# A change to a kernel

A Trainium2 kernel in raw Bass. Each change is traced through the code before it is run; then its result is given, and at the end why.

## The inputs

From the reference program:

~~~python
kernel_name = 'mk_dlrm_tower_d1_rec_r8_bd6c0c'
~~~

The reference program's inputs, by name, type and shape:

~~~text
dense_ctx: float32 [2048, 16]
ids: int32 [2048, 40]
tbl_0: float32 [1250, 32]
tbl_1: float32 [125000, 32]
tbl_2: float32 [125000, 32]
tbl_3: float32 [1000, 32]
tbl_4: float32 [1250, 32]
tbl_5: float32 [12500, 32]
tbl_6: float32 [12500, 32]
tbl_7: float32 [12500, 32]
tbl_8: float32 [1250, 32]
tbl_9: float32 [1250, 32]
tbl_10: float32 [12500, 32]
tbl_11: float32 [125000, 32]
tbl_12: float32 [1250, 32]
tbl_13: float32 [1000, 32]
tbl_14: float32 [1250, 32]
tbl_15: float32 [1250, 32]
tbl_16: float32 [125000, 32]
tbl_17: float32 [1000, 32]
tbl_18: float32 [1250, 32]
tbl_19: float32 [12500, 32]
tbl_20: float32 [12500, 32]
tbl_21: float32 [1000, 32]
tbl_22: float32 [12500, 32]
tbl_23: float32 [12500, 32]
tbl_24: float32 [1000, 32]
tbl_25: float32 [1250, 32]
tbl_26: float32 [1000, 32]
tbl_27: float32 [12500, 32]
tbl_28: float32 [12500, 32]
tbl_29: float32 [1250, 32]
tbl_30: float32 [12500, 32]
tbl_31: float32 [1000, 32]
tbl_32: float32 [125000, 32]
tbl_33: float32 [1250, 32]
tbl_34: float32 [1000, 32]
tbl_35: float32 [1000, 32]
tbl_36: float32 [1250, 32]
tbl_37: float32 [1250, 32]
tbl_38: float32 [1250, 32]
tbl_39: float32 [1000, 32]
W_top1: float32 [796, 512]
b_top1: float32 [512]
W_top2: float32 [512, 256]
b_top2: float32 [256]
W_top3: float32 [256, 1]
L0_rec_W: float32 [780, 32, 32]
~~~

## The kernel

This version passes the check below. Lines that stand in the diff are not repeated here, as marked.

~~~python
from contextlib import ExitStack
import numpy as np
import concourse.bass as bass
from concourse import mybir
B, F, D = 2048, 40, 32
P = 128
NB = 256
G = B // NB
T = NB // P
FC = P // D
C = F // FC
PARTS = 4
NCTX = 16
N1, N2 = 512, 256
M1, M2 = N1 // P, N2 // P
UNITS = [(ci, cj) for cj in range(C) for ci in range(cj + 1)]
NU = len(UNITS)
START = [c * (c + 1) // 2 for c in range(C + 1)]
UPB = 8
NZ = (NU + 1 + UPB - 1) // UPB
SLOTS = 5
SPLITS = 5
TILES = 2 * C + FC * (NU - C)
# ... lines 24 to 33 stand in the diff
    full = u - cj
    return 2 * cj + q if ci == cj else 2 * C + FC * full + q
def split_of(u):
    return tile_of(u, 0) // (FC * SU)
def fields_of(u, q, s):
    ci, cj = UNITS[u]
    if ci == cj:
        return FC * cj + (s + 1 + q) % FC, FC * cj + s
    return FC * ci + q, FC * cj + s
# ... lines 43 to 56 stand in the diff
        def ps(name, shape, dt):
# ... lines 58 to 75 stand in the diff
        ctx_t = sb("ctx_t", [P, NB], F32)
        w1_s = sb("w1_s", [P, NZ, N1], F32)
        w2_s = sb("w2_s", [P, M1, N2], F32)
        w3_s = sb("w3_s", [P, M2], F32)
        b1_s = sb("b1_s", [P, M1], F32)
        b2_s = sb("b2_s", [P, M2], F32)
        h1 = sb("h1", [P, M1, NB], F32)
        h2 = sb("h2", [P, M2, NB], F32)
        y_s = sb("y_s", [1, NB], F32)
# ... lines 85 to 93 stand in the diff
        gathered = [sem(f"gathered{s}") for s in range(SLOTS)]
# ... lines 95 to 107 stand in the diff
        y_ready = sem("y_ready")
        multiplied = sem("multiplied")
        reduced = sem("reduced")
        ctx_added = sem("ctx_added")
        z_copied = sem("z_copied")
        ctx_loaded = sem("ctx_loaded")
# ... lines 114 to 120 stand in the diff
                pool.wait_ge(ids_ready[c], g * 16 + 16)
                if not first or c >= SLOTS:
                    pool.wait_ge(transposed, g * C + (c - SLOTS + 1))
                pool.sem_inc(chunk_begun, 1)
                for t in range(T):
                    for f in range(FC):
                        k = t * FC + f
                        pool.indirect_dma_start(
                            out=rows[:, slot, t, f * D:(f + 1) * D], out_offset=None,
                            in_=tables[FC * c + f],
                            in_offset=bass.IndirectOffsetOnAxis(ap=idx[:, c, k:k + 1], axis=0),
                        ).then_inc(gathered[slot], 16)
        def gathered_value(g, c):
            per = 16 * T * FC
            return g * (per * C // SLOTS) + per * (c // SLOTS + 1)
        @block.gpsimd
        def _(pool):
            gather_group(pool, 0, True)
            with pool.Fori(1, G) as g:
                gather_group(pool, g, False)
        @block.sync
# ... lines 142 to 155 stand in the diff
                sp.wait_ge(gathered[c % SLOTS], gathered_value(g, c))
                sp.dma_start(idx[:, c, :], ids[:, bass.ds(g + 1, 1), c, :].rearrange("p a k -> p (a k)")).then_inc(ids_ready[c], 16)
            def load_ctx(g):
                sp.dma_start(ctx_t[0:NCTX, :], ctx[:, bass.ds(g * NB, NB)]).then_inc(ctx_loaded, 16)
# ... lines 160 to 178 stand in the diff
            sp.dma_start(w3_s[:, :], w3).then_inc(mlp_weights, 16)
            sp.dma_start(b1_s[:, :], b1).then_inc(mlp_weights, 16)
            sp.dma_start(b2_s[:, :], b2).then_inc(mlp_weights, 16)
            for c in range(C // 2, C):
                reload_ids(0, c)
            with sp.Fori(1, G - 1) as g:
                sp.wait_ge(ctx_added, g)
                load_ctx(g)
                for c in range(C // 2):
                    reload_ids(g, c)
                store_y(g - 1, bank_x_uses(g) + Y_USES)
                for c in range(C // 2, C):
                    reload_ids(g, c)
# ... lines 192 to 222 stand in the diff
            if ci == 0:
                v.wait_ge(stack_ready, g * C + (cj + 1))
            v.wait_ge(y_ready, g * NU + (p + 1))
            if p >= 2:
                v.wait_ge(reduced, g * NU + (p - 1))
            elif p == 0 and not first:
                v.wait_ge(reduced, g * NU)
            nc.vector.tensor_tensor(
# ... lines 231 to 278 stand in the diff
                a.wait_ge(multiplied, g * NU + START[c - SLOTS + 1])
            elif not young:
                a.wait_ge(multiplied, g * NU - NU + START[c + C - SLOTS + 1])
            nc.scalar.activation(x_chunk[:, c % SLOTS, :], p_x[:, 0:NB], ACT.Copy).then_inc(bank_x_read, 1)
            if not young:
# ... lines 284 to 295 stand in the diff
                nc.scalar.activation(h1[:, i, :], p_x[:, 0:NB], ACT.Relu,
                                     bias=b1_s[:, i:i + 1]).then_inc(bank_x_read, 1)
            elif i < M1 + M2:
                m = i - M1
                nc.scalar.activation(h2[:, m, :], p_x[:, 0:NB], ACT.Relu,
                                     bias=b2_s[:, m:m + 1]).then_inc(bank_x_read, 1)
            else:
# ... lines 303 to 340 stand in the diff
            scalar_group(a, G - 1, last=True)
            for i in range(PIECES):
                piece_out(a, G - 1, i, False)
        def transpose_chunk(t, n, c, bank_uses, young):
            t.wait_ge(x_low, n + 1)
            if not (young and c == 0):
                t.wait_ge(stack_ready, n)
# ... lines 348 to 359 stand in the diff
                t.wait_ge(stack_ready, g * C + (cj + 1))
            if first and (p == 0 or split_of(p) > max(split_of(u) for u in range(p))):
                t.wait_ge(s_placed[split_of(p)], N_PLACED)
            if p >= 2:
                t.wait_ge(multiplied, g * NU + (p - 1))
            elif p == 0 and not first:
                t.wait_ge(multiplied, g * NU)
            for q in range(n_tiles(p)):
# ... lines 368 to 383 stand in the diff
            if m == 0 and k >= 2:
                t.wait_ge(z_copied, g * NZ + (k - 1))
            elif p == 0 and not first:
                t.wait_ge(z_copied, g * NZ)
            t.wait_ge(multiplied, g * NU + (p + 1))
            for q in range(n_tiles(p)):
                begin = not any(n_tiles(u) > q for u in range(UPB * k, p))
                end = k < NZ - 1 and not any(n_tiles(u) > q for u in range(p + 1, UPB * (k + 1)))
                last = nc.tensor.matmul(p_z[D * q:D * q + D, k % 2, 0:NB], sel_s[:, m, :],
                                        prod[:, p % 2, q, :], start=begin, stop=end)
            last.then_inc(reduced, 1)
        def add_ctx(t, g):
            t.wait_ge(ctx_loaded, g * 16 + 16)
            for q in range(FC):
                last = nc.tensor.matmul(p_z[D * q:D * q + D, (NZ - 1) % 2, 0:NB], selc_s[:, q, :], ctx_t[:, :],
                                        start=False, stop=True)
            last.then_inc(ctx_added, 1)
        def dense_piece(t, g, i, bank_uses):
            if i == 0:
                t.wait_ge(z_copied, g * NZ + NZ)
            t.wait_ge(bank_x_read, bank_uses)
            if i < M1:
                for k in range(NZ):
                    last = nc.tensor.matmul(p_x[:, 0:NB], w1_s[:, k, i * P:(i + 1) * P], z[:, k, :],
                                            start=k == 0, stop=k == NZ - 1)
            elif i < M1 + M2:
                m = i - M1
                for k in range(M1):
                    last = nc.tensor.matmul(p_x[:, 0:NB], w2_s[:, k, m * P:(m + 1) * P], h1[:, k, :],
                                            start=k == 0, stop=k == M1 - 1)
            else:
                for k in range(M2):
                    last = nc.tensor.matmul(p_x[0:1, 0:NB], w3_s[:, k:k + 1], h2[:, k, :],
                                            start=k == 0, stop=k == M2 - 1)
            last.then_inc(piece_done, 1)
# ... lines 419 to 430 stand in the diff
                interact(t, g, p, first)
            reduce(t, g, NU - 2, first)
            reduce(t, g, NU - 1, first)
            add_ctx(t, g)
# ... lines 435 to 446 stand in the diff
            t.wait_ge(mlp_weights, 16 * 5)
            with t.Fori(1, G - 1) as g:
                tensor_group(t, g)
            uses = tensor_group(t, G - 1, last=True)
            for i in range(PIECES):
                dense_piece(t, G - 1, i, uses + i)
def _layouts():
    pair_of = {}
    for i in range(F):
        for j in range(i + 1, F):
            pair_of[i, j] = pair_of[j, i] = len(pair_of) // 2
    tile_pairs = np.zeros((TILES, FC), np.int64)
    z_pair = np.full(NZ * P, -1, np.int64)
    seen = set()
    for u in range(NU):
        for q in range(n_tiles(u)):
            for s in range(FC):
                pair = pair_of[fields_of(u, q, s)]
                tile_pairs[tile_of(u, q), s] = pair
                if pair not in seen:
                    seen.add(pair)
                    z_pair[(u // UPB) * P + D * q + FC * (u % UPB) + s] = pair
    for r in range(NCTX):
        z_pair[(NU // UPB) * P + D * (r // FC) + FC * (NU % UPB) + r % FC] = F * (F - 1) // 2 + r
    sel = np.zeros((P, UPB, D), np.float32)
    for s in range(FC):
        for m in range(UPB):
            sel[D * s:D * s + D, m, FC * m + s] = 1
# ... lines 475 to 485 stand in the diff
    w = w.reshape(CU, FC, FC, D, D)
    w1 = np.zeros((NZ * P, N1), np.float32)
    w1[z_pair >= 0] = a["W_top1"][z_pair[z_pair >= 0]]
    arrays = {
        "ids_in": ids,
        "ctx_in": a["dense_ctx"].T,
        "w_in": w.transpose(1, 3, 0, 2, 4).reshape(P, CU, P),
        "wt_in": w.transpose(1, 4, 0, 2, 3).reshape(P, CU, P),
        "w1_in": w1.reshape(NZ, P, N1).transpose(1, 0, 2),
        "b1_in": a["b_top1"].reshape(M1, P).T,
        "w2_in": a["W_top2"].reshape(M1, P, N2).transpose(1, 0, 2),
        "b2_in": a["b_top2"].reshape(M2, P).T,
# ... lines 498 to 503 stand in the diff
    arrays = {k: np.ascontiguousarray(v) for k, v in {**arrays, **tables}.items()}
    nc = bacc.Bacc("TRN2", target_bir_lowering=False, num_devices=1)
    aps = {k: nc.dram_tensor(k, v.shape, mybir.dt.from_np(v.dtype), kind="ExternalInput").ap()
# ... lines 507 to 513 stand in the diff
~~~

## The check

Each version is built for the chip and then run in the instruction-level simulator with its race detector on. The run must end, and the outputs must be finite and agree with the reference within bounds. A version can fail by a data race, a semaphore race, a deadlock, NaN or inf, wrong values, a read of memory that it has not written, or a refusal by the build. The simulator fills memory that was never written with NaN and refuses most reads of bytes that still belong to an earlier tile.

## Change 1, to the kernel above

~~~diff
--- before.py
+++ after.py
@@ -24,10 +24,18 @@
 CU = TILES // FC
 SU = CU // SPLITS
 PIECES = M1 + M2 + 1
-F32, BF16, I32, U32 = mybir.dt.float32, mybir.dt.bfloat16, mybir.dt.int32, mybir.dt.uint32
+NS = 16
+EXPONENT = 0x7F800000
+TINY = 2.0 ** -60
+X_EXP, S_EXP = 13, 12
+F32, F16, BF16 = mybir.dt.float32, mybir.dt.float16, mybir.dt.bfloat16
+I32, U32 = mybir.dt.int32, mybir.dt.uint32
+AX = mybir.AxisListType
 ALU, ACT = mybir.AluOpType, mybir.ActivationFunctionType
-LEAD_H, LEAD_R, LEAD_L, LEAD_T = 6, 5, 4, 3
-PIECE_AT = {1: 0, 2: 1, 4: 2, 5: 3, 6: 4, 8: 5, 9: 6}
+LEAD_S, LEAD_L, LEAD_T = 6, 4, 3
+PIECE_AT = {1: 0, 2: 1, 4: 2, 5: 3, 9: 4, 10: 5, 11: 6}
+TURN_AT = {UPB * k + 6: k for k in range(NZ - 1)} | {49: NZ - 1}
+UNDO_AT = {UPB * k + 8 - (k > 0): k for k in range(NZ - 1)} | {50: NZ - 1}
 SPLIT_AT = {-6: 0, -5: 1, 1: 2, 7: 3, 18: 4}
 def tile_of(u, q):
     ci, cj = UNITS[u]
@@ -43,14 +51,21 @@
 def n_tiles(u):
     return 2 if UNITS[u][0] == UNITS[u][1] else FC
 EARLY = sum(START[c] < LEAD_T for c in range(C))
-Y_USES = PIECES + sum(0 <= START[c] - LEAD_T <= max(PIECE_AT) for c in range(C))
-def bank_x_uses(g):
-    return g * (C + PIECES) + (EARLY - PIECES)
 def chunks_at(p, lead):
     own = [(c, False) for c in range(C) if START[c] - lead == p]
     nxt = [(c, True) for c in range(C) if START[c] - lead + NU == p]
     return own + nxt
-def build(nc, ids, ctx, w, wt, w1, b1, w2, b2, w3, sel, selc, eyef, tables, out):
+def bank_x_steps(p, first=False, last=False):
+    steps = [("chunk", c, nxt) for c, nxt in chunks_at(p, LEAD_T) if not (nxt and last)]
+    steps += [("turn", TURN_AT[p], False)] if p in TURN_AT else []
+    steps += [("undo", UNDO_AT[p], False)] if p in UNDO_AT else []
+    steps += [("dense", PIECE_AT[p], False)] if p in PIECE_AT and not first else []
+    return steps
+USES = sum(len(bank_x_steps(p)) for p in range(NU))
+Y_USES = sum(len(bank_x_steps(p)) for p in range(max(PIECE_AT) + 1))
+def bank_x_uses(g):
+    return g * USES + (EARLY - PIECES)
+def build(nc, ids, ctx, w, wt, w1, b1, w2, b2, w3, sel, selc, sel_undo, undo_rows, eyef, tables, out):
     with ExitStack() as stack:
         def sb(name, shape, dt):
             return stack.enter_context(nc.sbuf_tensor(name, shape, dt))
@@ -58,18 +73,30 @@
             return stack.enter_context(nc.psum_tensor(name, shape, dt))
         def sem(name):
             return stack.enter_context(nc.semaphore(name))
-        s_first = sb("s_first", [P, TILES, P], BF16)
-        s_second = sb("s_second", [P, TILES, P], BF16)
-        w_sum = sb("w_sum", [P, SU, P], F32)
-        w_swapped = sb("w_swapped", [P, SU, P], F32)
-        s_h = sb("s_h", [P, 2, SU, P], BF16)
-        s_m = sb("s_m", [P, 2, SU, P], BF16)
-        s_l = sb("s_l", [P, 2, SU, P], BF16)
+        s_parts = sb("s_parts", [P, TILES, P], F16)
+        w_sum = sb("w_sum", [P, CU, P], F32)
+        w_swapped = sb("w_swapped", [P, CU, P], F32)
+        s_h = sb("s_h", [P, 2, SU, P], F16)
+        s_l = sb("s_l", [P, 2, SU, P], F16)
+        w_max = sb("w_max", [P, SPLITS + 1], F32)
+        w_max_all = sb("w_max_all", [1, 3], F32)
+        ones = sb("ones", [1, P], F32)
+        s_power = sb("s_power", [P, 1], F32)
+        s_scale = sb("s_scale", [P, 1], F32)
+        undo_rows_s = sb("undo_rows_s", [NS, 2], F32)
+        undo_scale = sb("undo_scale", [NS, 1], F32)
+        sel_undo_f = sb("sel_undo_f", [NS, NZ, P], F32)
+        sel_undo_s = sb("sel_undo_s", [NS, NZ, P], BF16)
+        x_max = sb("x_max", [P, 2, T], F32)
+        x_clamped = sb("x_clamped", [P, 2, T], F32)
+        x_power = sb("x_power", [P, T, NS], F32)
+        x_scale = sb("x_scale", [P, 2, T], F32)
+        powers_t = sb("powers_t", [NS, NB], BF16)
+        undo = sb("undo", [P, 2, NB], F32)
         idx = sb("idx", [P, C, T * FC], I32)
         rows = sb("rows", [P, SLOTS, T, P], F32)
-        parts = sb("parts", [P, 2, T * FC, PARTS, D], BF16)
-        rest = sb("rest", [P, 2, T * FC, D], F32)
-        x_stack = sb("x_stack", [P, F, NB], BF16)
+        parts = sb("parts", [P, 2, T, FC, 2, D], F16)
+        x_stack = sb("x_stack", [P, F, NB], F16)
         x_chunk = sb("x_chunk", [P, SLOTS, NB], F32)
         prod = sb("prod", [P, 2, FC, NB], F32)
         z = sb("z", [P, NZ, NB], F32)
@@ -85,9 +112,9 @@
         sel_s = sb("sel_s", [P, UPB, D], F32)
         selc_s = sb("selc_s", [P, FC, D], F32)
         eye_f = sb("eye_f", [P, P], F32)
-        eye_b = sb("eye_b", [P, P], BF16)
+        eye_h = sb("eye_h", [P, P], F16)
         p_y = ps("p_y", [P, 2, FC, NB], F32)
-        p_stack = ps("p_stack", [P, FC, NB], BF16)
+        p_stack = ps("p_stack", [P, FC, NB], F16)
         p_x = ps("p_x", [P, 512], F32)
         p_z = ps("p_z", [P, 2, 512], F32)
         ids_ready = [sem(f"ids_ready{c}") for c in range(C)]
@@ -95,13 +122,19 @@
         chunk_begun = sem("chunk_begun")
         consts = sem("consts")
         mlp_weights = sem("mlp_weights")
-        w_loaded = sem("w_loaded")
-        s_summed, s_high, s_rest, s_mid, s_parts = (sem(n) for n in
-                                                    ("s_summed", "s_high", "s_rest", "s_mid", "s_parts"))
+        w_loaded = [sem(f"w_loaded{k}") for k in range(SPLITS)]
+        wt_loaded = [sem(f"wt_loaded{k}") for k in range(SPLITS)]
+        w_maxed, w_turned, w_power_known, s_power_out, s_scaled = (
+            sem(n) for n in ("w_maxed", "w_turned", "w_power_known", "s_power_out", "s_scaled"))
+        s_summed, s_high, s_low = (sem(n) for n in ("s_summed", "s_high", "s_low"))
+        vector_step = sem("vector_step")
         s_placed = [sem(f"s_placed{k}") for k in range(SPLITS)]
         zeroed = sem("zeroed")
         eye_cast = sem("eye_cast")
-        x_high, x_rest, x_mid, x_low = (sem(n) for n in ("x_high", "x_rest", "x_mid", "x_low"))
+        x_maxed, x_scaled, x_high, x_low = (sem(n) for n in ("x_maxed", "x_scaled", "x_high", "x_low"))
+        x_clamp, x_powered = sem("x_clamp"), sem("x_powered")
+        turned, powers_copied, undo_made, undo_copied, undo_cast = (
+            sem(n) for n in ("turned", "powers_copied", "undo_made", "undo_copied", "undo_cast"))
         transposed = sem("transposed")
         stack_ready = sem("stack_ready")
         bank_x_read = sem("bank_x_read")
@@ -114,7 +147,7 @@
         piece_done = sem("piece_done")
         y_stored = sem("y_stored")
         block = stack.enter_context(nc.Block())
-        N_PLACED = 16 * 6 * FC
+        N_PLACED = 16 * PARTS * FC
         def gather_group(pool, g, first):
             for c in range(C):
                 slot = c % SLOTS
@@ -142,14 +175,10 @@
         def _(sp):
             for c in range(C):
                 sp.dma_start(idx[:, c, :], ids[:, 0, c, :]).then_inc(ids_ready[c], 16)
-            def load_w(k):
-                sp.dma_start(w_sum[:, :, :], w[:, k * SU:(k + 1) * SU, :]).then_inc(w_loaded, 16)
-                sp.dma_start(w_swapped[:, :, :], wt[:, k * SU:(k + 1) * SU, :]).then_inc(w_loaded, 16)
             def place(k):
                 for q in range(FC):
-                    for dst, row, src in ((s_first, 0, s_h), (s_first, 1, s_h), (s_first, 2, s_h),
-                                          (s_first, 3, s_m), (s_second, 0, s_l), (s_second, 1, s_m)):
-                        tiles = dst[D * row:D * row + D, FC * SU * k:FC * SU * (k + 1), :]
+                    for row, src in enumerate((s_h, s_h, s_l, s_l)):
+                        tiles = s_parts[D * row:D * row + D, FC * SU * k:FC * SU * (k + 1), :]
                         sp.dma_start(tiles.rearrange("p (u q) n -> p u q n", q=FC)[:, :, q, :],
                                      src[D * q:D * q + D, k % 2, :, :]).then_inc(s_placed[k], 16)
             def reload_ids(g, c):
@@ -160,19 +189,24 @@
             def store_y(g, uses):
                 sp.wait_ge(bank_x_read, uses)
                 sp.dma_start(out[:, bass.ds(g * NB, NB)], y_s[:, :]).then_inc(y_stored, 16)
-            load_w(0)
+            for k in range(SPLITS):
+                sp.dma_start(w_sum[:, k * SU:(k + 1) * SU, :],
+                             w[:, k * SU:(k + 1) * SU, :]).then_inc(w_loaded[k], 16)
             sp.dma_start(eye_f[:, :], eyef).then_inc(consts, 16)
             sp.dma_start(sel_s[:, :, :], sel).then_inc(consts, 16)
             sp.dma_start(selc_s[:, :, :], selc).then_inc(consts, 16)
+            sp.dma_start(sel_undo_f[:, :, :], sel_undo).then_inc(consts, 16)
+            sp.dma_start(undo_rows_s[:, :], undo_rows).then_inc(consts, 16)
+            for k in range(SPLITS):
+                sp.dma_start(w_swapped[:, k * SU:(k + 1) * SU, :],
+                             wt[:, k * SU:(k + 1) * SU, :]).then_inc(wt_loaded[k], 16)
             sp.wait_ge(zeroed, 1)
             load_ctx(0)
             for k in range(SPLITS):
-                sp.wait_ge(s_parts, k + 1)
-                if k + 1 < SPLITS:
-                    load_w(k + 1)
                 if k == SPLITS - 1:
                     for c in range(C // 2):
                         reload_ids(0, c)
+                sp.wait_ge(s_low, k + 1)
                 place(k)
             sp.dma_start(w1_s[:, :, :], w1).then_inc(mlp_weights, 16)
             sp.dma_start(w2_s[:, :, :], w2).then_inc(mlp_weights, 16)
@@ -192,31 +226,81 @@
             sp.wait_ge(ctx_added, G - 1)
             load_ctx(G - 1)
             store_y(G - 2, bank_x_uses(G - 1) + Y_USES)
-            store_y(G - 1, G * (C + PIECES))
+            store_y(G - 1, G * USES)
             sp.wait_ge(y_stored, 16 * G)
+        steps = [0]
+        def in_turn(v, instruction):
+            steps[0] += 1
+            instruction.then_inc(vector_step, 1)
+            v.wait_ge(vector_step, steps[0])
+        def s_scale_step(v):
+            for k in range(SPLITS):
+                v.wait_ge(w_loaded[k], 16)
+                in_turn(v, nc.vector.tensor_reduce(w_max[:, k:k + 1],
+                                                   w_sum[:, k * SU:(k + 1) * SU, :].rearrange("p t n -> p (t n)"),
+                                                   AX.X, ALU.max, apply_absolute_value=True))
+            nc.vector.tensor_reduce(w_max[:, SPLITS:SPLITS + 1], w_max[:, 0:SPLITS], AX.X,
+                                    ALU.max).then_inc(w_maxed, 1)
+            v.wait_ge(w_turned, 1)
+            in_turn(v, nc.vector.tensor_reduce(w_max_all[:, 0:1], p_z[0:1, 1, 0:P], AX.X, ALU.max))
+            in_turn(v, nc.vector.tensor_scalar(w_max_all[:, 1:2], w_max_all[:, 0:1], TINY, None, ALU.max))
+            nc.vector.tensor_scalar(w_max_all[:, 2:3].bitcast(I32), w_max_all[:, 1:2].bitcast(I32),
+                                    EXPONENT, None, ALU.bitwise_and).then_inc(w_power_known, 1)
+            v.wait_ge(s_power_out, 1)
+            in_turn(v, nc.vector.tensor_copy(s_power[:, :], p_z[:, 1, 256:257]))
+            nc.vector.tensor_scalar(s_scale[:, :].bitcast(I32), s_power[:, :].bitcast(I32), -1.0,
+                                    float((254 + S_EXP) << 23), ALU.mult, ALU.add).then_inc(s_scaled, 1)
+            v.wait_ge(consts, 16 * 5)
+            in_turn(v, nc.vector.scalar_tensor_tensor(undo_scale[:, :], undo_rows_s[:, 0:1], s_power[0:NS, 0:1],
+                                                      undo_rows_s[:, 1:2], ALU.mult, ALU.add))
+            nc.vector.tensor_scalar(sel_undo_s[:, :, :], sel_undo_f[:, :, :], undo_scale[:, 0:1], None,
+                                    ALU.mult).then_inc(undo_cast, 1)
         def split_s_vector(v, k):
-            nc.vector.memset(s_second[2 * D:P, FC * SU * k:FC * SU * (k + 1), :]
-                             .rearrange("p t n -> p (t n)").bitcast(U32), 0).then_inc(zeroed, 1)
-            v.wait_ge(w_loaded, 32 * (k + 1))
-            nc.vector.tensor_tensor(w_sum[:, :, :], w_sum[:, :, :], w_swapped[:, :, :],
+            piece = slice(k * SU, (k + 1) * SU)
+            v.wait_ge(wt_loaded[k], 16)
+            nc.vector.tensor_tensor(w_sum[:, piece, :], w_sum[:, piece, :], w_swapped[:, piece, :],
                                     ALU.add).then_inc(s_summed, 1)
             v.wait_ge(s_high, k + 1)
-            nc.vector.tensor_tensor(w_sum[:, :, :], w_sum[:, :, :], s_h[:, k % 2, :, :],
-                                    ALU.subtract).then_inc(s_rest, 1)
-            v.wait_ge(s_mid, k + 1)
             if k >= 2:
                 v.wait_ge(s_placed[k - 2], N_PLACED)
-            nc.vector.tensor_tensor(s_l[:, k % 2, :, :], w_sum[:, :, :], s_m[:, k % 2, :, :],
-                                    ALU.subtract).then_inc(s_parts, 1)
-        def x_rest_step(v, n, c):
+            nc.vector.scalar_tensor_tensor(
+                s_l[:, k % 2, :, :].rearrange("p t n -> p (t n)"),
+                w_sum[:, piece, :].rearrange("p t n -> p (t n)"), s_scale[:, 0:1],
+                s_h[:, k % 2, :, :].rearrange("p t n -> p (t n)"), ALU.mult, ALU.subtract).then_inc(s_low, 1)
+        def x_scale_step(v, g, n, c, young, turns):
+            v.wait_ge(gathered[c % SLOTS], gathered_value(g, c))
+            if not (young and c < 2):
+                v.wait_ge(x_low, n - 1)
+            nc.vector.tensor_reduce(x_max[:, c % 2, :], rows[:, c % SLOTS, :, :], AX.X, ALU.max,
+                                    apply_absolute_value=True).then_inc(x_maxed, 1)
+            v.wait_ge(x_maxed, n + 1)
+            nc.vector.tensor_scalar(x_clamped[:, c % 2, :], x_max[:, c % 2, :], TINY, None,
+                                    ALU.max).then_inc(x_clamp, 1)
+            v.wait_ge(x_clamp, n + 1)
+            if turns is not None:
+                v.wait_ge(turned, turns)
+            nc.vector.tensor_scalar(x_power[:, :, c].bitcast(I32), x_clamped[:, c % 2, :].bitcast(I32),
+                                    EXPONENT, None, ALU.bitwise_and).then_inc(x_powered, 1)
+            v.wait_ge(x_powered, n + 1)
+            nc.vector.tensor_scalar(x_scale[:, c % 2, :].bitcast(I32), x_power[:, :, c].bitcast(I32), -1.0,
+                                    float((254 + X_EXP) << 23), ALU.mult, ALU.add).then_inc(x_scaled, 1)
+        def x_low_step(v, n, c):
             v.wait_ge(x_high, n + 1)
-            nc.vector.tensor_tensor(rest[:, c % 2, :, :],
-                                    rows[:, c % SLOTS, :, :].rearrange("p t (f d) -> p (t f) d", f=FC),
-                                    parts[:, c % 2, :, 0, :], ALU.subtract).then_inc(x_rest, 1)
-        def x_low_step(v, n, c):
-            v.wait_ge(x_mid, n + 1)
-            nc.vector.tensor_tensor(parts[:, c % 2, :, 2, :], rest[:, c % 2, :, :], parts[:, c % 2, :, 1, :],
-                                    ALU.subtract).then_inc(x_low, 1)
+            for t in range(T):
+                last = nc.vector.scalar_tensor_tensor(
+                    parts[:, c % 2, t, :, 1, :], rows[:, c % SLOTS, t, :].rearrange("p (f d) -> p f d", f=FC),
+                    x_scale[:, c % 2, t:t + 1], parts[:, c % 2, t, :, 0, :], ALU.mult, ALU.subtract)
+            last.then_inc(x_low, 1)
+        def z_out(v, g, k, first):
+            v.wait_ge(undo_copied, g * NZ + (k + 1))
+            if k < NZ - 1:
+                v.wait_ge(reduced, g * NU + UPB * (k + 1))
+            else:
+                v.wait_ge(ctx_added, g + 1)
+            if k == 0 and not first:
+                v.wait_ge(piece_done, g * PIECES - PIECES + M1)
+            nc.vector.tensor_tensor(z[:, k, :], p_z[:, k % 2, 0:NB], undo[:, k % 2, :],
+                                    ALU.mult).then_inc(z_copied, 1)
         def product(v, g, p, first):
             ci, cj = UNITS[p]
             nt = n_tiles(p)
@@ -231,48 +315,58 @@
                 prod[:, p % 2, 0:nt, :], p_y[:, p % 2, 0:nt, :],
                 x_chunk[:, cj % SLOTS, :].unsqueeze(1).broadcast_to([P, nt, NB]),
                 ALU.mult).then_inc(multiplied, 1)
-        def vector_prepare(v, g, p, last):
+        def turns_before(g, p):
+            k = sum(at < p for at in TURN_AT)
+            return g * NZ + k if k or not isinstance(g, int) or g else None
+        def vector_prepare(v, g, p, first, last):
             for c, nxt in chunks_at(p, LEAD_L):
                 if not (nxt and last):
                     x_low_step(v, (g + 1) * C + c if nxt else g * C + c, c)
-            for c, nxt in chunks_at(p, LEAD_R):
+            for c, nxt in chunks_at(p, LEAD_S):
                 if not (nxt and last):
-                    x_rest_step(v, (g + 1) * C + c if nxt else g * C + c, c)
+                    gg = g + 1 if nxt else g
+                    x_scale_step(v, gg, gg * C + c, c, first and not nxt, turns_before(g, p))
         def vector_group(v, g, first=False, last=False):
             for p in range(NU):
                 if first and p in SPLIT_AT:
                     split_s_vector(v, SPLIT_AT[p])
-                vector_prepare(v, g, p, last)
+                vector_prepare(v, g, p, first, last)
                 product(v, g, p, first)
+                if p % UPB == 1 and p > UPB:
+                    z_out(v, g, p // UPB - 1, first)
+            z_out(v, g, NZ - 1, first)
         @block.vector
         def _(v):
             nc.vector.memset(ctx_t[:, :], 0.0).then_inc(zeroed, 1)
-            for p in range(-LEAD_H, 0):
+            nc.vector.memset(x_power[:, :, :], 1.0).then_inc(zeroed, 1)
+            nc.vector.memset(ones[:, :], 1.0).then_inc(zeroed, 1)
+            v.wait_ge(zeroed, 3)
+            s_scale_step(v)
+            for p in range(-LEAD_S, 0):
                 if p in SPLIT_AT:
                     split_s_vector(v, SPLIT_AT[p])
-                vector_prepare(v, 0, p, False)
+                vector_prepare(v, 0, p, True, False)
             vector_group(v, 0, first=True)
             with v.Fori(1, G - 1) as g:
                 vector_group(v, g)
             vector_group(v, G - 1, last=True)
         def split_s_scalar(a, k):
             a.wait_ge(s_summed, k + 1)
+            if k == 0:
+                a.wait_ge(s_scaled, 1)
             if k >= 2:
                 a.wait_ge(s_placed[k - 2], N_PLACED)
-            nc.scalar.activation(s_h[:, k % 2, :, :], w_sum[:, :, :], ACT.Copy).then_inc(s_high, 1)
-            a.wait_ge(s_rest, k + 1)
-            nc.scalar.activation(s_m[:, k % 2, :, :], w_sum[:, :, :], ACT.Copy).then_inc(s_mid, 1)
-        def x_high_step(a, g, n, c, young):
-            a.wait_ge(gathered[c % SLOTS], gathered_value(g, c))
+            nc.scalar.activation(s_h[:, k % 2, :, :], w_sum[:, k * SU:(k + 1) * SU, :], ACT.Copy,
+                                 scale=s_scale[:, 0:1]).then_inc(s_high, 1)
+        def x_high_step(a, n, c, young):
+            a.wait_ge(x_scaled, n + 1)
             if not (young and c < 2):
                 a.wait_ge(transposed, n - 1)
-            nc.scalar.activation(
-                parts[:, c % 2, :, 0:PARTS:PARTS - 1, :],
-                rows[:, c % SLOTS, :, :].rearrange("p t (f d) -> p (t f) d", f=FC)
-                .unsqueeze(2).broadcast_to([P, T * FC, 2, D]), ACT.Copy).then_inc(x_high, 1)
-        def x_mid_step(a, n, c):
-            a.wait_ge(x_rest, n + 1)
-            nc.scalar.activation(parts[:, c % 2, :, 1, :], rest[:, c % 2, :, :], ACT.Copy).then_inc(x_mid, 1)
+            for t in range(T):
+                last = nc.scalar.activation(parts[:, c % 2, t, :, 0, :],
+                                            rows[:, c % SLOTS, t, :].rearrange("p (f d) -> p f d", f=FC),
+                                            ACT.Copy, scale=x_scale[:, c % 2, t:t + 1])
+            last.then_inc(x_high, 1)
         def transposed_out(a, g, n, c, young):
             a.wait_ge(transposed, n + 1)
             if c >= SLOTS:
@@ -284,12 +378,14 @@
                 a.wait_ge(y_ready, g * NU - NU + START[C - 1] + c + 1)
             nc.scalar.activation(x_stack[:, FC * c:FC * (c + 1), :], p_stack[:, :, :],
                                  ACT.Copy).then_inc(stack_ready, 1)
-        def z_out(a, g, k):
-            if k < NZ - 1:
-                a.wait_ge(reduced, g * NU + UPB * (k + 1))
-            else:
-                a.wait_ge(ctx_added, g + 1)
-            nc.scalar.activation(z[:, k, :], p_z[:, k % 2, 0:NB], ACT.Copy).then_inc(z_copied, 1)
+        def powers_out(a, g, k):
+            a.wait_ge(turned, g * NZ + (k + 1))
+            nc.scalar.activation(powers_t[:, :], p_x[0:NS, 0:NB], ACT.Copy).then_inc(bank_x_read, 1)
+        def undo_out(a, g, k, first):
+            a.wait_ge(undo_made, g * NZ + (k + 1))
+            if not (first and k < 2):
+                a.wait_ge(z_copied, g * NZ + (k - 1))
+            nc.scalar.activation(undo[:, k % 2, :], p_x[:, 0:NB], ACT.Copy).then_inc(bank_x_read, 1)
         def piece_out(a, g, i, young):
             a.wait_ge(piece_done, g * PIECES + (i + 1))
             if i < M1:
@@ -303,38 +399,28 @@
                 if not young:
                     a.wait_ge(y_stored, g * 16)
                 nc.scalar.activation(y_s[:, :], p_x[0:1, 0:NB], ACT.Copy).then_inc(bank_x_read, 1)
-        def scalar_prepare(a, g, p, first, last):
-            for c, nxt in chunks_at(p, LEAD_T):
-                if not (nxt and last):
-                    gg = g + 1 if nxt else g
-                    transposed_out(a, gg, gg * C + c, c, first and not nxt)
-            for c, nxt in chunks_at(p, LEAD_R):
-                if not (nxt and last):
-                    x_mid_step(a, (g + 1) * C + c if nxt else g * C + c, c)
-            for c, nxt in chunks_at(p, LEAD_H):
-                if not (nxt and last):
-                    gg = g + 1 if nxt else g
-                    x_high_step(a, gg, gg * C + c, c, first and not nxt)
-        def scalar_group(a, g, first=False, last=False, second=False):
-            for p in range(NU):
+        def scalar_group(a, g, first=False, last=False, positions=range(NU)):
+            for p in positions:
                 if first and p in SPLIT_AT:
                     split_s_scalar(a, SPLIT_AT[p])
-                scalar_prepare(a, g, p, first, last)
-                if not first and p in PIECE_AT:
-                    piece_out(a, g - 1, PIECE_AT[p], False)
-                for k in range(NZ - 1):
-                    if p == UPB * k + UPB + 1:
-                        z_out(a, g, k)
-            z_out(a, g, NZ - 1)
+                for kind, i, nxt in bank_x_steps(p, first, last):
+                    if kind == "chunk":
+                        gg = g + 1 if nxt else g
+                        transposed_out(a, gg, gg * C + i, i, first and not nxt)
+                    elif kind == "turn":
+                        powers_out(a, g, i)
+                    elif kind == "undo":
+                        undo_out(a, g, i, first)
+                    else:
+                        piece_out(a, g - 1, i, False)
+                for c, nxt in chunks_at(p, LEAD_S):
+                    if not (nxt and last):
+                        x_high_step(a, (g + 1) * C + c if nxt else g * C + c, c, first and not nxt)
         @block.scalar
         def _(a):
-            a.wait_ge(consts, 48)
-            nc.scalar.activation(eye_b[:, :], eye_f[:, :], ACT.Copy).then_inc(eye_cast, 1)
-            for p in range(-LEAD_H, 0):
-                if p in SPLIT_AT:
-                    split_s_scalar(a, SPLIT_AT[p])
-                scalar_prepare(a, 0, p, True, False)
-            scalar_group(a, 0, first=True)
+            a.wait_ge(consts, 16 * 5)
+            nc.scalar.activation(eye_h[:, :], eye_f[:, :], ACT.Copy).then_inc(eye_cast, 1)
+            scalar_group(a, 0, first=True, positions=range(-LEAD_S, NU))
             a.wait_ge(mlp_weights, 16 * 5)
             with a.Fori(1, G - 1) as g:
                 scalar_group(a, g)
@@ -348,12 +434,26 @@
                 t.wait_ge(bank_x_read, bank_uses)
             for s in range(T):
                 for f in range(FC):
-                    nc.tensor.transpose(p_stack[:, f, s * P:(s + 1) * P],
-                                        parts[:, c % 2, s * FC + f, :, :].rearrange("p a d -> p (a d)"),
-                                        eye_b[:, :])
+                    for half in range(0, P, 2 * D):
+                        nc.tensor.transpose(p_stack[half:half + 2 * D, f, s * P:(s + 1) * P],
+                                            parts[:, c % 2, s, f, :, :].rearrange("p a d -> p (a d)"),
+                                            eye_h[:, :])
             for s in range(T):
                 last = nc.tensor.transpose(p_x[:, s * P:(s + 1) * P], rows[:, c % SLOTS, s, :], eye_f[:, :])
             last.then_inc(transposed, 1)
+        def turn_powers(t, g, p, bank_uses):
+            done = sum(START[c] - LEAD_S <= p for c in range(C))
+            early = sum(START[c] - LEAD_S + NU <= p for c in range(C))
+            t.wait_ge(x_powered, g * C + (done + early))
+            t.wait_ge(bank_x_read, bank_uses)
+            for s in range(T):
+                last = nc.tensor.matmul(p_x[0:NS, s * P:(s + 1) * P], x_power[:, s, :], eye_f[:, :],
+                                        start=True, stop=True)
+            last.then_inc(turned, 1)
+        def lay_out_undo(t, k, bank_uses):
+            t.wait_ge(bank_x_read, bank_uses)
+            nc.tensor.matmul(p_x[:, 0:NB], sel_undo_s[:, k, :], powers_t[:, :],
+                             start=True, stop=True).then_inc(undo_made, 1)
         def interact(t, g, p, first):
             ci, cj = UNITS[p]
             if ci == 0:
@@ -368,16 +468,13 @@
                 tile = tile_of(p, q)
                 if ci != cj:
                     x_i = x_stack[:, FC * ci + q, :]
-                    nc.tensor.matmul(p_y[:, p % 2, q, :], s_first[:, tile, :], x_i, start=True, stop=False)
-                    last = nc.tensor.matmul(p_y[:, p % 2, q, :], s_second[:, tile, :], x_i,
-                                            start=False, stop=True)
+                    last = nc.tensor.matmul(p_y[:, p % 2, q, :], s_parts[:, tile, :], x_i,
+                                            start=True, stop=True)
                 else:
-                    for weights, begin in ((s_first, True), (s_second, False)):
-                        for s in range(FC):
-                            x_i = x_stack[:, fields_of(p, q, s)[0], :]
-                            last = nc.tensor.matmul(p_y[D * s:D * s + D, p % 2, q, :],
-                                                    weights[:, tile, D * s:D * s + D], x_i,
-                                                    start=begin, stop=not begin)
+                    for s in range(FC):
+                        x_i = x_stack[:, fields_of(p, q, s)[0], :]
+                        last = nc.tensor.matmul(p_y[D * s:D * s + D, p % 2, q, :],
+                                                s_parts[:, tile, D * s:D * s + D], x_i, start=True, stop=True)
             last.then_inc(y_ready, 1)
         def reduce(t, g, p, first):
             k, m = p // UPB, p % UPB
@@ -419,12 +516,15 @@
         def tensor_group(t, g, first=False, last=False):
             uses = EARLY if first else bank_x_uses(g)
             for p in range(NU):
-                for c, nxt in chunks_at(p, LEAD_T):
-                    if not (nxt and last):
-                        transpose_chunk(t, (g + 1) * C + c if nxt else g * C + c, c, uses, False)
-                        uses = uses + 1
-                if not first and p in PIECE_AT:
-                    dense_piece(t, g - 1, PIECE_AT[p], uses)
+                for kind, i, nxt in bank_x_steps(p, first, last):
+                    if kind == "chunk":
+                        transpose_chunk(t, (g + 1) * C + i if nxt else g * C + i, i, uses, False)
+                    elif kind == "turn":
+                        turn_powers(t, g, p, uses)
+                    elif kind == "undo":
+                        lay_out_undo(t, i, uses)
+                    else:
+                        dense_piece(t, g - 1, i, uses)
                     uses = uses + 1
                 if p >= 2:
                     reduce(t, g, p - 2, first)
@@ -435,12 +535,18 @@
             return uses
         @block.tensor
         def _(t):
-            t.wait_ge(consts, 48)
+            t.wait_ge(consts, 16 * 5)
+            t.wait_ge(w_maxed, 1)
+            nc.tensor.matmul(p_z[0:1, 1, 0:P], w_max[:, SPLITS:SPLITS + 1], eye_f[:, :],
+                             start=True, stop=True).then_inc(w_turned, 1)
+            t.wait_ge(w_power_known, 1)
+            nc.tensor.matmul(p_z[:, 1, 256:257], ones[:, :], w_max_all[:, 2:3],
+                             start=True, stop=True).then_inc(s_power_out, 1)
             t.wait_ge(eye_cast, 1)
-            t.wait_ge(zeroed, 2)
+            t.wait_ge(undo_cast, 1)
             uses = 0
-            for p in range(-LEAD_H, 0):
-                for c, _nxt in chunks_at(p, LEAD_T):
+            for p in range(-LEAD_S, 0):
+                for _kind, c, _nxt in bank_x_steps(p, first=True):
                     transpose_chunk(t, c, c, uses, True)
                     uses += 1
             tensor_group(t, 0, first=True)
@@ -475,11 +581,20 @@
     selc = np.zeros((P, FC, D), np.float32)
     for r in range(NCTX):
         selc[r, r // FC, FC * (NU % UPB) + r % FC] = 1
-    return tile_pairs, z_pair, sel, selc
+    sel_undo = np.zeros((NS, NZ, P), np.float32)
+    for u in range(NU):
+        for q in range(FC):
+            first = D * q + FC * (u % UPB)
+            sel_undo[UNITS[u][0], u // UPB, first:first + FC] = 1
+            sel_undo[C, NU // UPB, D * q + FC * (NU % UPB):D * q + FC * (NU % UPB) + FC] = 1
+    undo_rows = np.zeros((NS, 2), np.float32)
+    undo_rows[:C, 0] = 2.0 ** -(X_EXP + S_EXP)
+    undo_rows[C:, 1] = 1
+    return tile_pairs, z_pair, sel, selc, sel_undo, undo_rows
 def kernel(**inputs):
     import concourse.bacc as bacc
     from concourse.bass_utils import run_bass_kernel_spmd
-    tile_pairs, z_pair, sel, selc = _layouts()
+    tile_pairs, z_pair, sel, selc, sel_undo, undo_rows = _layouts()
     a = {k: np.asarray(v) for k, v in inputs.items()}
     ids = a["ids"].reshape(G, T, P, C, FC).transpose(2, 0, 3, 1, 4).reshape(P, G, C, T * FC)
     w = a["L0_rec_W"][tile_pairs]
@@ -498,6 +613,8 @@
         "w3_in": a["W_top3"].reshape(M2, P).T,
         "sel_in": sel,
         "selc_in": selc,
+        "sel_undo_in": sel_undo,
+        "undo_rows_in": undo_rows,
         "eye_in": np.eye(P, dtype=np.float32),
     }
     tables = {f"table{f}_in": a[f"tbl_{f}"] for f in range(F)}
@@ -507,7 +624,8 @@
            for k, v in arrays.items()}
     out = nc.dram_tensor("y_out", (1, B), F32, kind="ExternalOutput").ap()
     build(nc, aps["ids_in"], aps["ctx_in"], aps["w_in"], aps["wt_in"], aps["w1_in"], aps["b1_in"],
-          aps["w2_in"], aps["b2_in"], aps["w3_in"], aps["sel_in"], aps["selc_in"], aps["eye_in"],
+          aps["w2_in"], aps["b2_in"], aps["w3_in"], aps["sel_in"], aps["selc_in"], aps["sel_undo_in"],
+          aps["undo_rows_in"], aps["eye_in"],
           [aps[f"table{f}_in"] for f in range(F)], out)
     r = run_bass_kernel_spmd(nc, [arrays], core_ids=[0])
     return r.results[0]["y_out"].reshape(B, 1)
~~~

### Trace

1. Hunk by hunk, without judgement.
 - Constants: F16, NS=16, TINY, X_EXP, S_EXP, `LEAD_S, LEAD_L, LEAD_T = 6, 4, 3`, PIECE_AT, TURN_AT, UNDO_AT.
 - `bank_x_steps`, USES, Y_USES, `bank_x_uses`: a new count of uses of PSUM bank p_x.
 - Buffers: s_first/s_second become s_parts (F16). w_sum and w_swapped grow to CU. Scale, power and `undo` buffers are new; parts and x_stack become F16; `rest` goes. p_stack becomes F16.
 - Semaphores: w_loaded and wt_loaded become per split. New ones include w_maxed, w_turned, vector_step, x_maxed, x_scaled, turned, powers_copied, undo_made, undo_copied, undo_cast.
 - Sync queue: whole w loads, five consts, four placements per q, new store_y counts.
 - Vector queue: s_scale_step, x_scale_step, x_low_step, split_s_vector; z_out moves here from the scalar queue.
 - Scalar queue: powers_out, undo_out, scaled copies, one shared walk through bank_x_steps.
 - Tensor queue: half transposes, turn_powers, lay_out_undo, one matmul per tile where `ci != cj`, two preliminary matmuls in p_z bank 1.
 - Host: sel_undo and undo_rows.

2. Sizes. NU=55, C=10, NZ=7, SU=10, PIECES=7, START=0,1,3,6,10,15,21,28,36,45. The two old s buffers held 102400 bytes a partition, while s_parts holds 51200. The w buffers grow from 10240 to 51200. `s_m` (5120) and `rest` (2048) go, and the other additions are about 9 KB. The total does not grow materially over the passing kernel, so space closes.

3. Do the p_x counts agree? With LEAD_T=3, own chunks fall at p=0,3,7,12,18,25,33,42 and next chunks at 52,53, which makes ten. Seven turns, seven undos and seven pieces give USES=31. Group 0 uses EARLY=2 plus 10+14=26, and `bank_x_uses(1)` = 31-5 = 26. For y, steps through p=11 are three chunks, one turn, one undo and seven pieces, so Y_USES=12. The end total is 243-2+7=248=`G * USES`. These counts close.

4. Scale arithmetic. `float((254 + S_EXP) << 23)` minus the bits of 2^e gives 2^(12-e). A scaled w is below 2^13 and a sum below 2^14, inside fp16. X is below 2^14. The integers have few significant bits, so the fp32 ALU keeps them exact. undo_rows carries 2^-25, matching X_EXP+S_EXP. Row 10 carries 1 for the ctx rows at offset 28 of block 6. The values close.

5. Startup handshakes. w_max column 5 goes through `w_maxed` to a [1,128] matmul, back through `w_turned`. The ones matmul has lhsT [1,128] and rhs [1,1], after `w_power_known`. Is `ones` ready? Vector passes `v.wait_ge(zeroed, 3)` before s_scale_step, so it is. Each dependent vector pair goes through in_turn, which meets the Trainium skill's vector page, where the drain alone does not make a same-engine read-after-write safe. s_scale reaches vector's later read through s_scaled, then s_high. sel_undo_s reaches the tensor queue through `undo_cast`. This closes.

6. Could x_power be overwritten during a turn? At p=6, done counts -6,-5,-3,0,4, so turn 0 waits for x_powered 5. The write of chunk 5 at p=9 waits for turned 1. In the middle, p=22 writes chunk 7 after turned 2, and turn 2 waits for x_powered 8. At p=49, next chunk 0 is written after turned g*7+6, and turn 6 waits for g*10+11. Next chunk 1 at p=50 waits for turned g*7+7. Turn 6 covers units 48 to 54 with ci 3 to 9, so the newer chunk 0 meets only zeros. Ordered.

7. Parts and scales. x_scale slot c%2 is rewritten after `v.wait_ge(x_low, n - 1)`, which covers both readers of n-2. x_high waits for `transposed, n - 1` before rewriting parts, and x_low follows x_high. The stack rows h,l,h,l meet s_parts rows h,h,l,l, which gives all four products. Closed.

8. Is powers_t safe? lay_out_undo k waits for bank_x_read over every prior use, including powers_out. Its next overwrite waits for turn k+1, behind the undo matmul on the tensor queue; the Trainium skill's TensorE page states that matmuls complete in program order. Safe.

9. The undo buffer. NZ is odd, so group g's k=0 and group g-1's k=6 share slot 0. undo_out with k=0 waits only for `z_copied` g*7-1, one short of the previous k=6. Does this race? At p=1 dense piece 0 waits for z_copied g*7, and scalar's piece_out at p=1 waits for that piece before undo_out at p=8. The order holds by that path.

10. The hand-over from undo_out to z_out. z_out starts with `v.wait_ge(undo_copied, g * NZ + (k + 1))`; for g=0, k=0 it needs 1. Who raises `undo_copied`? The name is new in this diff, so its increments must be in the diff. The natural writer is undo_out: `nc.scalar.activation(undo[:, k % 2, :], p_x[:, 0:NB], ACT.Copy).then_inc(bank_x_read, 1)`. That raises bank_x_read only. powers_out likewise raises bank_x_read. lay_out_undo raises undo_made, turn_powers raises turned, and the cast in s_scale_step raises undo_cast. No other line names undo_copied except its declaration and the wait. It stays at 0.

11. Followed forward. In group 0 vector issues product 9, then z_out(0) because 9 % 8 == 1 and 9 > 8. It waits for undo_copied ≥ 1 for ever. Product 10 is behind it on the same queue, so multiplied stops at 10. At p=12 the tensor queue issues reduce of unit 10, whose `t.wait_ge(multiplied, g * NU + (p + 1))` needs 11. z_copied stays 0, so scalar's undo_out with k=2 could not pass either. Sync then waits for results that never come. No timing lets the run continue.

12. Is something met earlier? Steps 5 to 9 show ordered accesses before p=9. The F16 transposes write F16 PSUM tiles in two halves of 64 partitions, at partitions 0 and 64. Activation takes a [P,1] scale, which the Trainium skill's ScalarE page allows as a pointer operand. No refusal shows in the printed lines.

13. Weighing. The odd-NZ reuse of `undo` closes by the dense path and the x_power reuse by turned. The missing increment of undo_copied is certain on every schedule and is met in the first group, at product 9. The forecast is a hang with vector waiting in its first z_out.

Verdict before the run: it deadlocks (chance of passing: 2 in 100).

### Result

The version deadlocked.

~~~text
DeadlockException: Deadlock detected!
simulate(): machine quiescent with 5 timeline(s) still parked — deadlock:
  The program has branches, so an instruction said to be still to come may never run.
  Core 0: DVE is stuck at I-1010 (EventSemaphore, just before kernel.py:302): undo_copied (Sem153) is 0 and must be >= 1. Nothing found on this core adds to it.
  Core 0: ACT is stuck at I-2121 (EventSemaphore, just before kernel.py:376): transposed (Sem155) is 5 and must be >= 6. PE I-2862 (Matmult, kernel.py:442) would add 1, but comes 18 instructions after I-2844, where PE is stuck; 24 more instructions would add to it.
  Core 0: PL is stuck at I-332 (EventSemaphore, just before kernel.py:161): transposed (Sem155) is 5 and must be >= 6. PE I-2862 (Matmult, kernel.py:442) would add 1, but comes 18 instructions after I-2844, where PE is stuck; 24 more instructions would add to it.
  Core 0: PE is stuck at I-2844 (EventSemaphore, just before kernel.py:438): x_low (Sem147) is 5 and must be >= 6. DVE I-1018 (TensorScalarPtr, kernel.py:290) would add 1, but comes 5 instructions after I-1010, where DVE is stuck; 24 more instructions would add to it.
  Core 0: SP is stuck at I-726 (DMACopy, kernel.py:182): s_low (Sem135) is 4 and must be >= 5. DVE I-1061 (TensorScalarPtr, kernel.py:266) would add 1, but comes 32 instructions after I-1010, where DVE is stuck.
~~~

## Trying a fix

Step 10: DVE (I-1010) needs undo_copied at 1, and nothing adds. `undo_out` already raises `bank_x_read`, so `z_out` can count that. Same slip in `turn_powers`: its last-group turn at p=49 needs x_powered 81, with 80 available; `early` must exclude skipped next chunks.

~~~diff
--- before.py
+++ after.py
@@ -134,6 +134,5 @@
         x_maxed, x_scaled, x_high, x_low = (sem(n) for n in ("x_maxed", "x_scaled", "x_high", "x_low"))
         x_clamp, x_powered = sem("x_clamp"), sem("x_powered")
-        turned, powers_copied, undo_made, undo_copied, undo_cast = (
-            sem(n) for n in ("turned", "powers_copied", "undo_made", "undo_copied", "undo_cast"))
+        turned, undo_made, undo_cast = (sem(n) for n in ("turned", "undo_made", "undo_cast"))
         transposed = sem("transposed")
         stack_ready = sem("stack_ready")
@@ -293,5 +292,6 @@
             last.then_inc(x_low, 1)
         def z_out(v, g, k, first):
-            v.wait_ge(undo_copied, g * NZ + (k + 1))
+            uses = [step for q in range(NU) for step in bank_x_steps(q, first)]
+            v.wait_ge(bank_x_read, (EARLY if first else bank_x_uses(g)) + (uses.index(("undo", k, False)) + 1))
             if k < NZ - 1:
                 v.wait_ge(reduced, g * NU + UPB * (k + 1))
@@ -442,7 +442,7 @@
                 last = nc.tensor.transpose(p_x[:, s * P:(s + 1) * P], rows[:, c % SLOTS, s, :], eye_f[:, :])
             last.then_inc(transposed, 1)
-        def turn_powers(t, g, p, bank_uses):
+        def turn_powers(t, g, p, bank_uses, last):
             done = sum(START[c] - LEAD_S <= p for c in range(C))
-            early = sum(START[c] - LEAD_S + NU <= p for c in range(C))
+            early = 0 if last else sum(START[c] - LEAD_S + NU <= p for c in range(C))
             t.wait_ge(x_powered, g * C + (done + early))
             t.wait_ge(bank_x_read, bank_uses)
@@ -521,5 +521,5 @@
                         transpose_chunk(t, (g + 1) * C + i if nxt else g * C + i, i, uses, False)
                     elif kind == "turn":
-                        turn_powers(t, g, p, uses)
+                        turn_powers(t, g, p, uses, last)
                     elif kind == "undo":
                         lay_out_undo(t, i, uses)
~~~

The first `z_out` now waits for bank_x_read 7: two early chunks, chunks 2 to 4, turn 0 and undo 0. These increments come from the scalar queue in order, so the count proves that the copy is complete. Each undo precedes its `z_out` without a cycle. The last turn now waits for 80. The new risks are an offset in the count and faults of race or value beyond product 9 that the hang hid; the recounted orders make a pass likely. Chance of passing: 80 in 100.

The patched version passed the check.

The run confirms both waits for the simulator: it ended with agreeing outputs, and no chip was used. The patch cures the hang. `undo_out` raises `bank_x_read` in scalar order, so the count adds no more order than an increment of `undo_copied` would, and no overlap or part of the change is given up. The `early` hunk was not tested alone; its need rests on the count of 81 against 80.

## Why change 1 failed

The deciding rule, from the code and the message, is that a wait needs reachable increments. Before the change `z_out` stood on the scalar queue and waited for `reduced` or `ctx_added`, which the tensor queue raises.

The second fault breaks the same rule: a wait may count only increments that will be issued, and the last group prepares no next chunk. The old kernel had no `turn_powers` to count next chunks.

A chip would hang too: unsatisfiable semaphore waits are a cause of hangs.

The trace in hindsight. The forecast was right; step 10 decided it, and the message confirms its search for increments.

Step 6 reads the wait of turn 6 rightly, but "At p=49, next chunk 0 is written" is false for the last group. No next chunk is prepared there, so the wait for g*10+11 could not be met: a second deadlock, which the trace missed. The first run stopped before it; the patched version removes it with `early = 0 if last`.

Step 11 is false in one knock-on: "At p=12 the tensor queue issues reduce of unit 10". `transpose_chunk` for chunk 5 comes first at p=12, and the queue parks there on `x_low` 6.

The first result settled the hang alone. The patched version's pass bears out the p_x counts and scales of later groups in the simulator.

To carry over. When a change introduces semaphores or waits, match each wait with increments that name its semaphore and reach its count, and evaluate every wait value in the last group too, where work for a next group is skipped.
